# A change to a kernel

A Trainium2 kernel in raw Bass. Each change is traced through the code before it is run; then its result is given, and at the end why.

## The inputs

The reference program's inputs, by name, type and shape:

~~~text
x: float32 [3125, 128]
src: int32 [100000]
dst: int32 [100000]
edge_weight: float32 [100000]
edge_weight1: float32 [100000, 1]
L0_gnn_W1: float32 [128, 128]
L0_gnn_W2: float32 [128, 128]
L0_gnn_w_ih: float32 [384, 256]
L0_gnn_w_hh: float32 [384, 128]
L0_gnn_b_ih: float32 [384]
L0_gnn_b_hh: float32 [384]
L1_gnn_alpha_logits: float32 [4]
L2_gnn_Wq_w: float32 [128, 256]
L2_gnn_Wq_b: float32 [256]
L2_gnn_Wk_w: float32 [128, 256]
L2_gnn_Wk_b: float32 [256]
L2_gnn_Wo_w: float32 [1280, 128]
L2_gnn_Wo_b: float32 [128]
L3_gnn_msg_w1: float32 [257, 128]
L3_gnn_msg_b1: float32 [128]
L3_gnn_msg_w2: float32 [128, 128]
L3_gnn_msg_b2: float32 [128]
L3_gnn_upd_w1: float32 [256, 128]
L3_gnn_upd_b1: float32 [128]
L3_gnn_upd_w2: float32 [128, 128]
L3_gnn_upd_b2: float32 [128]
~~~

## The kernel

This version passes the check below. Parts that the changes do not touch are left out, as marked.

~~~python
import concourse.bass as bass
from concourse import mybir
from contextlib import ExitStack
F32 = mybir.dt.float32
F16 = mybir.dt.float16
BF16 = mybir.dt.bfloat16
I32 = mybir.dt.int32
ALU = mybir.AluOpType
ACT = mybir.ActivationFunctionType
AX = mybir.AxisListType
N = 3125
E = 100000
D = 128
B = 125
NB = N // B
WPB = 10
WIN = (12, 13)
NW = NB * WPB
TE = 128
CT = 7
NT = CT * 128
PAD = 4000
FAR = 100000.0
RANGE_BITS = 10
RANGE = 1 << RANGE_BITS
KW = tuple(n * NB for n in WIN)
KEVEN = KW[1] + 1
SPANS = 128
BLOCKS_AT, COUNTS_AT = 2 * SPANS, 3 * SPANS
HEADS = 2
ORDER = 4
PANELS = 5
# ... lines 33 to 37 left out
CHUNKS = [(c, min(512, N - c)) for c in range(0, N, 512)]
GROUPS = [(g, min(4, NB - g)) for g in range(0, NB, 4)]
class Counter:
    def __init__(self, eng):
        self.eng = eng
# ... lines 43 to 49 left out
        self.eng, self.sem, self.n = eng, sem, 0
# ... lines 51 to 69 left out
    def sb(self, name, shape, dt=F32):
        return self.ctx.enter_context(self.nc.sbuf_tensor(f"{self.name}_{name}", shape, dt))
    def ps(self, name="ps"):
        return self.ctx.enter_context(self.nc.psum_tensor(f"{self.name}_{name}", [128, 8, 512], F32))
    def sem(self, name):
        sem = self.nc.alloc_semaphore(f"{self.name}_{name}")
        self.sems.append(sem)
        return sem
def bc(ap, n):
    return ap.unsqueeze(2).to_broadcast([ap.shape[0], ap.shape[1], n])
SPLIT = ((0, 112), (112, B))
LANDED = 16 * len(SPLIT)
def by_parts(eng, out, in_, sem):
    for p0, p1 in SPLIT:
        eng.dma_start(out[p0:p1], in_[p0:p1]).then_inc(sem, 16)
# ... lines 85 to 90 left out
class Ranges:
    def __init__(self, eng, g, slots):
        self.eng, self.g = eng, g
        regs = [[eng.alloc_register(name=f"range{slots}_{i}_{k}") for k in range(2)] for i in range(slots + 1)]
        self.regs, self.now = regs[:slots], regs[slots]
    def load(self, i, at):
        both = self.eng.value_load(self.g.bounds[0:1, bass.ds(at, 1)], min_val=0, max_val=NT * RANGE)
        for r, val in zip(self.regs[i], (both >> RANGE_BITS, both & (RANGE - 1))):
            self.eng.reg_mov(r, val)
    def range(self, i):
        for r, val in zip(self.now, self.regs[i]):
            self.eng.reg_mov(r, val)
        return [self.eng.snap(r, min_val=0, max_val=E // TE + 1) for r in self.now]
def setup_phase(nc, g, io):
    with Phase(nc, "setup") as ph:
# ... lines 106 to 114 left out
        ones = ph.sb("ones", [128, 128])
# ... lines 116 to 120 left out
        both = ph.sb("both", [128, 4])
        ps = ph.ps()
        s_pad = ph.sem("pad")
        s_in = ph.sem("in")
        s_x = ph.sem("x")
        s_const = ph.sem("const")
        s_f = ph.sem("f")
        s_tr = ph.sem("tr")
# ... lines 129 to 132 left out
        s_row = ph.sem("row")
        s_d = ph.sem("d")
        norm = Norm(ph, g.x, g.h)
        block = ph.ctx.enter_context(nc.Block())
        @block.scalar
        def _(a):
            norm.scalar(a)
        full = E // TE
        rows, tail = full - 128 * (CT - 1), E - full * TE
        @block.sync
        def _(sp):
            by_parts(sp, g.x, io["x"].rearrange("(b p) d -> p b d", p=B), s_x)
            sp.wait_ge(s_pad, 4)
            for r, a in zip(raw, (io["dst"], io["src"], io["w"], io["ea"])):
                sp.dma_start(r[:, 0:CT - 1, :],
                             a[0:128 * (CT - 1) * TE].rearrange("(c q p) -> q c p", q=128, p=TE)).then_inc(s_in, 16)
                sp.dma_start(r[0:rows, CT - 1, :],
                             a[128 * (CT - 1) * TE:full * TE].rearrange("(q p) -> q p", p=TE)).then_inc(s_in, 16)
                sp.dma_start(r[rows:rows + 1, CT - 1, 0:tail],
                             a[full * TE:E].rearrange("(q p) -> q p", q=1)).then_inc(s_in, 16)
        @block.gpsimd
        def _(pool):
# ... lines 155 to 157 left out
            pool.memset(g.ident[:], 0.0).then_inc(s_const, 1)
# ... lines 159 to 169 left out
                          allow_small_or_imprecise_dtypes=True).then_inc(s_const, 1)
            for q in range(2):
                pool.iota(g.win_base[:, q, :], [[-sum(KW), NW // 2]], base=-q * KW[0], channel_multiplier=0,
                          allow_small_or_imprecise_dtypes=True)
            pool.iota(g.block_base[:], [[-B, NB]], base=0, channel_multiplier=0,
                      allow_small_or_imprecise_dtypes=True)
            pool.memset(ones[:], 1.0).then_inc(s_const, 1)
            pool.memset(g.h[:, :, D:D + 1], 1.0).then_inc(s_const, 1)
        @block.tensor
        def _(pe):
            pe.wait_ge(s_const, 12)
            pe.wait_ge(s_in, 192)
            pe.wait_ge(s_f, 2)
            for i, a in enumerate((dst_q, src_q, raw[2], raw[3])):
                for c in range(CT):
                    last = pe.transpose(ps[:, 2 * i + c // 4, (c % 4) * 128:(c % 4) * 128 + 128], a[:, c, :], g.ident[:])
                last.then_inc(s_tr, 1)
# ... lines 187 to 196 left out
            last.then_inc(s_row, 1)
        @block.vector
        def _(v):
# ... lines 200 to 241 left out
            for k in range(3):
                lo, hi = lim[:, 2 * k:2 * k + 1], lim[:, 2 * k + 1:2 * k + 2]
# ... lines 244 to 249 left out
                if k < 2:
                    do(v.tensor_tensor(hi, hi, lo, ALU.subtract))
                    do(v.tensor_scalar(hi, hi, 1.0, None, ALU.max))
                else:
                    do(v.tensor_scalar(hi, hi, 1.0, 0.0, ALU.add, ALU.max))
                do(v.scalar_tensor_tensor(both[:, k:k + 1], lo, float(RANGE), hi, ALU.mult, ALU.add))
# ... lines 256 to 262 stand in the diff
    def __init__(self, ph, x, out):
        self.x, self.out = x, out
        self.xc = ph.sb("norm_xc", [B, NB, D])
# ... lines 266 to 271 left out
        self.s_done = [ph.sem(f"norm{i}") for i in range(2)]
    def wait(self, eng):
        for sem in self.s_done:
            eng.wait_ge(sem, 1)
    def vector(self, v):
# ... lines 277 to 280 left out
        v.tensor_scalar(m[:], m[:], -1.0 / D, None, ALU.mult).then_inc(self.s_mean, 1)
# ... lines 282 to 302 left out
        for b in range(self.SCALED):
            last = a.activation(self.out[:, b, 0:D], self.xc[:, b, :], ACT.Relu, scale=self.r[:, b:b + 1])
        last.then_inc(self.s_done[1], 1)
# ... lines 306 to 324 stand in the diff
            one(2, t + 1, n)
class Counts:
    def __init__(self, eng, g):
        self.eng, self.g = eng, g
# ... lines 329 to 342 stand in the diff
            one(1, n)
            one(2, n)
def build_phase(nc, g, dr, io, w):
    with Phase(nc, "build") as ph:
# ... lines 347 to 352 left out
        adj_t = [ph.sb(f"adj_t{i}", [B, N]) for i in range(2)]
        rowsum = ph.sb("rowsum", [B, NB, NB])
        ps = ph.ps()
# ... lines 356 to 360 left out
        s_weight = ph.sem("weight")
        s_high = ph.sem("high")
        s_low = ph.sem("low")
        s_tr = ph.sem("tr")
        s_moved = [ph.sem(f"moved{i}") for i in range(2)]
        s_n1 = ph.sem("n1")
        s_n1c = ph.sem("n1c")
        s_sum = ph.sem("sum")
        s_adjout = [ph.sem(f"adjout{i}") for i in range(2)]
        s_cntout = [ph.sem(f"cntout{i}") for i in range(2)]
        s_weights = ph.sem("weights")
# ... lines 372 to 378 stand in the diff
        def weight_bank(j):
            return j % 2
        def count_bank(j):
# ... lines 382 to 384 left out
        def in_block(tile, j):
            at = (j // 2) * sum(WIN) + (j % 2) * WIN[0]
            return tile[:, :, at:at + WIN[j % 2]]
        def before(d, j, parity):
# ... lines 389 to 396 stand in the diff
                block_of(pair * 2 + 1, 1, pair)
# ... lines 398 to 404 stand in the diff
        @block.vector
        def _(v):
            spans = Spans(v, g)
            def one(q, e):
                def tile(s, t, n):
                    at = bass.ds(t, 1)
                    v.wait_ge(s_free[s], n)
                    v.tensor_scalar(lanes[s][:], g.key_id[:, 0:128], g.lane[:, at], g.one_w3[:, at],
                                    ALU.is_equal, ALU.mult).then_inc(s_lanes[s], 1)
                    v.tensor_scalar(keys[s][:, 0:KW[q] + q], g.key_id[:, 0:KW[q] + q], g.key[:, at],
                                    g.win_base[:, q, bass.ds(e, 1)], ALU.subtract, ALU.is_equal).then_inc(s_keys[s], 1)
                return tile
            def low(w, j, parity):
                v.wait_ge(s_high, w + 1)
                v.tensor_tensor(in_block(cnt[parity][1], j), in_psum(count_bank(j), j), in_block(cnt[parity][0], j),
                                ALU.subtract).then_inc(s_low, 1)
            def row_sums(f, parity, i):
                at = slice(5 * i, 5 * i + 5)
                last = v.tensor_reduce(rowsum[:, bass.ds(f, 1), at].rearrange("p a k -> p (a k)"),
                                       adj[parity][0:B, at, :], AX.X, ALU.add)
                if i == 4:
                    last.then_inc(s_sum, 1)
# ... lines 427 to 451 stand in the diff
        @block.scalar
        def _(a):
            spans = Spans(a, g)
            def tile(s, t, n):
                a.wait_ge(s_lanes[s], n)
                a.wait_ge(s_free[s], n)
                a.activation(scaled[s][:], half(lanes[s], 1), ACT.Copy,
                             scale=g.w12[:, bass.ds(t, 1)]).then_inc(s_scaled[s], 1)
            def out_of_psum(w, j, parity, d, pair):
                a.wait_ge(s_opened, w + 2)
                if j == 0 and d is not None:
                    a.wait_ge(s_cntout[parity], (pair + 1 - parity) * (2 * LANDED) + 1)
                    a.wait_ge(s_n1, d)
                    a.wait_ge(s_sum, d)
                a.activation(in_block(cnt[parity][0], j), in_psum(count_bank(j), j), ACT.Copy,
                             accum_out=g.winsum[:, bass.ds(w, 1)]).then_inc(s_high, 1)
                a.activation(in_block(adj[parity], j), in_psum(weight_bank(j), j), ACT.Copy).then_inc(s_weight, 1)
            def n1_out(f):
                a.wait_ge(s_n1, f + 2)
                a.activation(g.n1[:, bass.ds(f, 1), :].rearrange("p a k -> p (a k)"), ps[0:B, N1, 0:D + 1],
                             ACT.Copy).then_inc(s_n1c, 1)
            def copy(out, in_):
# ... lines 474 to 496 stand in the diff
        def _(pe):
            counts = Counts(pe, g)
            def one(j):
                def tile(s, n):
                    first = s == 0
# ... lines 502 to 506 left out
                    pe.matmul(ps[:, weight_bank(j), 0:KW[j % 2]], half(lanes[s], 0), keys[s][:, 0:KW[j % 2]],
                              start=first, stop=False, skip_group_check=True)
                    pe.wait_ge(s_scaled[s], n)
                    for i in range(2):
                        last = pe.matmul(ps[:, weight_bank(j), 0:KW[j % 2]], half(scaled[s], i),
                                         keys[s][:, 0:KW[j % 2]], start=False, stop=False, skip_group_check=True)
# ... lines 513 to 523 stand in the diff
                                        g.ident[0:B, 0:B])
                last.then_inc(s_tr, 1)
            def neighbours(f, parity, j):
# ... lines 527 to 533 left out
            def finish(f, parity, j):
                if j == 1:
                    pe.wait_ge(s_weight, f * WPB + WPB)
                if 1 <= j <= NG:
                    transposed_group(f, parity, j - 1)
                if j >= 1:
                    neighbours(f, parity, j)
            def block_of(d, parity, pair):
                for j in range(WPB):
                    w = d * WPB + j
                    if j >= 2 or parity is not None:
                        pe.wait_ge(s_low, w - 1)
                        pe.wait_ge(s_weight, w - 1)
# ... lines 547 to 556 stand in the diff
            for part in range(2):
                pe.sem_inc(s_moved[part], 1)
            blocks(pe, block_of)
            pe.drain().then_inc(s_opened, 1)
            for j in range(1, WPB):
                finish(NB - 1, 0, j)
        @block.sync
        def _(sp):
            load_gate_weights(sp, io, w, s_weights)
            for i in range(2):
                sp.sem_inc(s_adjout[i], 1)
                sp.sem_inc(s_cntout[i], 1)
            def out_of(d, parity):
                sp.wait_ge(s_high, sp.snap(d * WPB + WPB))
                sp.wait_ge(s_low, sp.snap(d * WPB + WPB))
                sp.sem_inc(s_tick, 1)
# ... lines 573 to 583 left out
            for i in range(2):
                sp.wait_ge(s_cntout[i], (NB + 1 - i) // 2 * (2 * LANDED) + 1)
                sp.wait_ge(s_adjout[i], (NB + 1 - i) // 2 * LANDED + 1)
# ... lines 587 to 589 left out
def program(nc, io, out):
    ctx = ExitStack()
    Phase.used.clear()
    with ctx:
        def sb(name, shape, dt=F32):
            return ctx.enter_context(nc.sbuf_tensor(name, shape, dt))
        g, dr, w = Obj(), Obj(), Obj()
        dr.cnt = nc.dram_tensor("cnt_panels", (2, NB, B, N), BF16, kind="Internal").ap()
        dr.adj_t = nc.dram_tensor("adj_rows", (NB, B, N), F32, kind="Internal").ap()
        dr.table = nc.dram_tensor("src_table", (N, D), F32, kind="Internal").ap()
        g.x = sb("x", [B, NB, D])
        g.h = sb("h", [B, NB, D + 1])
        g.ident = sb("ident", [128, 128])
        g.dst = sb("dst", [128, NT])
# ... lines 604 to 610 stand in the diff
        g.deg = sb("deg", [B, NB])
        g.bias_rows = sb("bias_rows", [3, BIAS_MESSAGE + D], BF16)
        with ExitStack() as gates:
# ... lines 614 to 634 left out
def bias_rows(nc, g, io, w, ph):
    n = g.bias_rows.shape[1]
    left, part, kept = (ph.sb(name, [3, n]) for name in ("bias_left", "bias_part", "bias_kept"))
# ... lines 638 to 640 left out
    def run(pool):
        for at, name in ((BIAS_QK, "Wq_b"), (BIAS_QK + HEADS * D, "Wk_b"), (BIAS_MESSAGE, "mb1")):
# ... lines 643 to 649 left out
        for i in range(3):
# ... lines 651 to 654 left out
            do(pool.tensor_scalar(part[:], part[:], g.ident[0:3, i:i + 1], None, ALU.mult))
            do(pool.tensor_copy(kept[:], part[:]) if i == 0 else
               pool.tensor_tensor(kept[:], kept[:], part[:], ALU.add))
        do(pool.tensor_copy(g.bias_rows[:], kept[:]))
    return run
# ... lines 660 to 683 stand in the diff
        if beside:
# ... lines 685 to 772 stand in the diff
        last = pe.transpose(ps[:, bank, j * B:(j + 1) * B], in_(b), ident[0:B, 0:B])
    last.then_inc(sem, 1)
# ... lines 775 to 782 left out
def weights_phase(nc, g, io, w):
    with Phase(nc, "gruw") as ph:
        wih_t = ph.sb("wih_t", [128, 2, 3 * D])
        ps = ph.ps()
        s_tr = ph.sem("tr")
# ... lines 788 to 790 left out
        block = ph.ctx.enter_context(nc.Block())
# ... lines 792 to 831 left out
        def _(a):
            a.wait_ge(s_c, 4)
            a.activation(w.alpha[:], w.alpha[:], ACT.Exp).then_inc(s_c, 1)
def gru_phase(nc, g, w, n2):
    with Phase(nc, "gru") as ph:
# ... lines 837 to 839 left out
        ones = ph.sb("ones", [3, B], BF16)
        ps = ph.ps()
        s_one = ph.sem("one")
        s_tr = ph.sem("tr")
# ... lines 844 to 849 left out
        block = ph.ctx.enter_context(nc.Block())
# ... lines 851 to 854 left out
        def _(pe):
# ... lines 856 to 862 left out
            for b in range(NB):
                at = slice(b * B, (b + 1) * B)
# ... lines 865 to 874 left out
        def _(a):
            for k, (i, b0, n) in enumerate(jobs):
                if k % 2 == 0:
                    a.wait_ge(s_tr, k + 1)
                    a.activation(tr[i][:, b0 * B:(b0 + n) * B], ps[:, k % 8, 0:n * B], ACT.Copy).then_inc(s_c[0], 1)
            for b in range(NB):
                a.wait_ge(s_g, b + 1)
                a.activation(rz[:, b, :], ps[0:B, 2 * (b % 3), 0:2 * D], ACT.Sigmoid).then_inc(s_sig, 1)
            a.wait_ge(s_t, NB)
            a.activation(t[:], t[:], ACT.Tanh).then_inc(s_nn, 1)
# ... lines 885 to 909 left out
        ones = ph.sb("ones", [B, 1])
        onerow = ph.sb("onerow", [3, B], BF16)
        ksum = ph.sb("ksum", [D, HEADS])
        ps = ph.ps()
        s_in = ph.sem("in")
        s_one = ph.sem("one")
        s_wo = ph.sem("wo")
        s_tr = ph.sem("tr")
# ... lines 918 to 929 left out
        norm = Norm(ph, g.x, g.h)
        block = ph.ctx.enter_context(nc.Block())
# ... lines 932 to 934 left out
        def _(sp):
            for i, n in enumerate(("Wq", "Wk")):
                sp.dma_start(wqk[:, i, :], io[n + "_w"]).then_inc(s_in, 16)
            sp.dma_start(a2.wo[:], io["Wo_w"].rearrange("(t p) k -> p t k", p=D)).then_inc(s_wo, 16)
            sp.dma_start(a2.wob[:], io["Wo_b"].rearrange("(a k) -> a k", a=1).to_broadcast([B, D])).then_inc(s_wo, 16)
            sp.wait_ge(s_wo, 32)
# ... lines 941 to 1035 left out
def term_phase(nc, g, dr, a2, k, last_term, panels):
    with Phase(nc, f"term{k}") as ph:
        R = 2
        PER = 5
        CUTS = 0 if last_term else NB // PER
        W = HEADS * D
        NG = len(GROUPS)
# ... lines 1043 to 1048 left out
        row = ph.sb("row", [1, B])
        most = ph.sb("most", [1, 1])
        ps = ph.ps()
        s_most = ph.sem("most")
        s_flag = ph.sem("flag")
        s_tr = ph.sem("tr")
        s_tc = ph.sem("tc")
        s_y = ph.sem("y")
# ... lines 1057 to 1061 left out
        s_row = ph.sem("row")
        s_d = ph.sem("d")
        block = ph.ctx.enter_context(nc.Block())
# ... lines 1065 to 1068 left out
            def _(sp):
                for i in range(EARLY):
                    by_parts(sp, panels.buf[i][:], dr.cnt[0, i, :, :], panels.s_in[i])
# ... lines 1072 to 1119 left out
        def _(pool):
            if k == 0:
                pool.memset(a2.xp[:, :, 0, W:W + 1], 1.0)
# ... lines 1123 to 1170 left out
def count_phase(nc, g, dr, a2, k, panels):
    R = PANELS
    STEPS = NB // R
    W = HEADS * D
    lo = D if k == 0 else 0
# ... lines 1176 to 1178 left out
        ps = ph.ps()
        s_zero = ph.sem("zero")
        s_used = [ph.sem(f"used{i}") for i in range(R)]
        s_added = [ph.sem(f"added{i}") for i in range(R)]
        s_tick = ph.sem("tick")
        block = ph.ctx.enter_context(nc.Block())
        @block.gpsimd
        def _(pool):
            pool.memset(a2.t[:], 0.0).then_inc(s_zero, 1)
        @block.sync
        def _(sp):
            nparts = sp.value_load(a2.nparts[0:1, 0:1], min_val=1, max_val=2)
            for i in range(EARLY, R):
                by_parts(sp, panel[i][:], dr.cnt[0, i, :, :], s_in[i])
            rows = dr.cnt.rearrange("q a p n -> (q a) p n")
            with sp.Fori(1, nparts * STEPS) as step:
                for i in range(R):
                    sp.wait_ge(s_used[i], step)
                    sp.sem_inc(s_tick, 1)
                    by_parts(sp, panel[i][:], rows[bass.ds(step * R + i, 1), :, :]
                             .rearrange("a p n -> p (a n)"), s_in[i])
# ... lines 1200 to 1232 left out
def combine_phase(nc, g, a2, k):
    W = HEADS * D
    with Phase(nc, f"comb{k}") as ph:
# ... lines 1236 to 1238 left out
        ps = ph.ps()
        s_one = ph.sem("one")
        s_at = ph.sem("at")
        s_free = ph.sem("free")
        s_d = ph.sem("d")
        block = ph.ctx.enter_context(nc.Block())
        K = 8
        @block.tensor
        def _(pe):
            pe.wait_ge(s_one, 1)
            for b in range(NB):
                if b >= K:
                    pe.wait_ge(s_free, b - K + 1)
                pe.matmul(ps[0:B, b % K, 0:W], onerow[:], a2.vsum[:], start=True, stop=False, skip_group_check=True)
                for h in range(HEADS):
                    at = slice(h * D, (h + 1) * D)
                    last = pe.matmul(ps[0:B, b % K, at], a2.qs_t[:, h, b * B:(b + 1) * B], a2.kv[:, at], start=False,
                                     stop=True, skip_group_check=True)
                last.then_inc(s_at, 1)
        @block.vector
        def _(v):
# ... lines 1260 to 1270 left out
            for b in range(NB):
                v.wait_ge(s_at, b + 1)
                for h in range(HEADS):
                    at = slice(h * D, (h + 1) * D)
# ... lines 1275 to 1279 left out
def message_table_phase(nc, g, dr, io, a3):
    with Phase(nc, "table") as ph:
# ... lines 1282 to 1284 left out
        ps = ph.ps()
        s_in = ph.sem("in")
        s_one = ph.sem("one")
        s_tr = ph.sem("tr")
# ... lines 1289 to 1292 left out
        norm = Norm(ph, g.x, g.h)
        block = ph.ctx.enter_context(nc.Block())
        @block.sync
        def _(sp):
            sp.dma_start(w1[:], io["mw1"][0:2 * D, :].rearrange("(a p) k -> p a k", p=D)).then_inc(s_in, 16)
            sp.dma_start(a3.q_all[B:B + 1, :, :],
                         io["mw1"][2 * D:2 * D + 1, :].unsqueeze(1).to_broadcast([1, NB, D])).then_inc(s_in, 16)
            sp.wait_ge(s_pc[0], NB)
            by_parts(sp, dr.table.rearrange("(b p) d -> p b d", p=B), src[:], s_out)
            sp.wait_ge(s_out, LANDED)
            sp.wait_ge(s_in, 32)
        @block.tensor
        def _(pe):
# ... lines 1306 to 1312 left out
            for b in range(NB):
# ... lines 1314 to 1318 left out
                pe.matmul(ps[0:B, b % 8, D:2 * D], onerow[:], g.bias_rows[:, BIAS_MESSAGE:BIAS_MESSAGE + D],
                          start=False, stop=True,
                          skip_group_check=True).then_inc(s_p, 1)
        @block.scalar
        def _(a):
            norm.scalar(a)
            for k, (b0, n) in enumerate(GROUPS):
                if k % 2 == 0:
                    a.wait_ge(s_tr, k + 1)
                    a.activation(a3.h_t[:, b0 * B:(b0 + n) * B], ps[:, k, 0:n * B], ACT.Copy).then_inc(s_c[0], 1)
            for b in range(NB):
                a.wait_ge(s_p, b + 1)
                a.activation(src[:, b, :], ps[0:B, b % 8, 0:D], ACT.Copy).then_inc(s_pc[0], 1)
        @block.vector
        def _(v):
            v.memset(onerow[:], 1.0).then_inc(s_one, 1)
            norm.vector(v)
            for k, (b0, n) in enumerate(GROUPS):
                if k % 2 == 1:
                    v.wait_ge(s_tr, k + 1)
                    v.tensor_copy(a3.h_t[:, b0 * B:(b0 + n) * B], ps[:, k, 0:n * B]).then_inc(s_c[1], 1)
            for b in range(NB):
                v.wait_ge(s_pc[0], b + 1)
                v.tensor_copy(a3.q_all[0:B, b, :], ps[0:B, b % 8, D:2 * D]).then_inc(s_pc[1], 1)
def edge_phase(nc, g, dr, a3):
    S = 5
    with Phase(nc, "edge") as ph:
        idx = [ph.sb(f"idx{s}", [128, 1], I32) for s in range(S)]
        rows = [ph.sb(f"rows{s}", [128, D]) for s in range(S)]
# ... lines 1348 to 1351 left out
        ps = ph.ps()
        s_lane = ph.sem("lane")
        s_idx = [ph.sem(f"idx{s}") for s in range(S)]
        s_rows = [ph.sem(f"rows{s}") for s in range(S)]
        s_hot = [ph.sem(f"hot{s}") for s in range(S)]
        s_tr = [ph.sem(f"tr{s}") for s in range(S)]
# ... lines 1358 to 1360 left out
        s_sum = [ph.sem(f"sum{s}") for s in range(S)]
        s_out = ph.sem("out")
        s_tick = ph.sem("tick")
        block = ph.ctx.enter_context(nc.Block())
        SUMS = S
# ... lines 1366 to 1372 stand in the diff
        def _(pool):
            pool.iota(lane_id[:], [[1, B]], base=0, channel_multiplier=0,
# ... lines 1375 to 1381 stand in the diff
                    pool.wait_ge(s_idx[s], n)
                    pool.sem_inc(s_tick, 1)
                    pool.indirect_dma_start(rows[s][:], None, dr.table,
                                            bass.IndirectOffsetOnAxis(ap=idx[s][:], axis=0)).then_inc(s_rows[s], 16)
            with pool.Fori(0, NB) as d:
                tiles(pool, ranges, d, gather)
        @block.vector
# ... lines 1389 to 1395 stand in the diff
                    n = rounds.next()
                    def index(s):
                        v.wait_ge(s_pre[s], n)
                        v.tensor_copy(idx[s][:], g.src_idx[:, bass.ds(t + s, 1)]).then_inc(s_idx[s], 1)
                    index(0)
                    index(1)
                    for s in range(S):
                        at = bass.ds(t + s, 1)
                        v.wait_ge(s_sum[s], n)
                        v.tensor_scalar(hot[s][:, 0:B], lane_id[:], g.dst[:, at], g.block_base[:, bass.ds(d, 1)],
                                        ALU.subtract, ALU.is_equal)
                        v.tensor_copy(hot[s][:, B:B + 1], g.ea[:, at]).then_inc(s_hot[s], 1)
                        if s + 2 < S:
                            index(s + 2)
                tiles(v, ranges, d, one_hot)
        @block.tensor
# ... lines 1412 to 1418 stand in the diff
                pe.sem_inc(s_pre[s], 1)
            with pe.Fori(0, NB) as d:
                def turned(s, n):
                    pe.wait_ge(s_hot[s], n)
                    pe.transpose(ps[0:B + 1, s, 0:128], hot[s][:], g.ident[:]).then_inc(s_tr[s], 1)
                def before_relu(s, n, landed):
# ... lines 1425 to 1428 left out
                    pe.matmul(ps[:, s, 128:256], g.ident[:], rows[s][:], start=False, stop=True).then_inc(s_pre[s], 1)
                def summed(s, n, start=False, stop=False):
                    pe.wait_ge(s_act[s], n)
                    pe.matmul(ps[:, SUMS, 0:B], act[s][:], hot[s][:, 0:B], start=start, stop=stop,
                              skip_group_check=True).then_inc(s_sum[s], 1)
                def messages(t, first):
# ... lines 1435 to 1442 left out
                    for s in range(S):
# ... lines 1444 to 1448 left out
                        if s >= 1:
                            summed(s - 1, n, start=first and s == 1)
                tiles(pe, ranges, d, messages)
                summed(S - 1, pe.snap(rounds.reg), stop=True)
        @block.scalar
# ... lines 1454 to 1460 stand in the diff
                a.activation(a3.agg_t[:, bass.ds(d * B, B)], ps[:, SUMS, 0:B], ACT.Copy).then_inc(s_out, 1)
            def block_of(d, before):
                def steps(t, first):
                    n = rounds.next()
                    def turned(s):
                        a.wait_ge(s_tr[s], n)
                        a.activation(hot_t[s][:], ps[0:B + 1, s, 0:128], ACT.Copy).then_inc(s_hot_t[s], 1)
# ... lines 1468 to 1482 left out
def update_phase(nc, g, io, a3, out):
    with Phase(nc, "upd") as ph:
# ... lines 1485 to 1495 left out
        ps = ph.ps()
        s_in = ph.sem("in")
        s_t = ph.sem("t")
        s_tc = ph.sem("tc")
# ... lines 1500 to 1506 left out
        s_x = ph.sem("x")
        s_out = ph.sem("out")
        block = ph.ctx.enter_context(nc.Block())
        @block.sync
        def _(sp):
            sp.dma_start(mw2[:], io["mw2"]).then_inc(s_in, 16)
            sp.dma_start(mb2[:], io["mb2"].rearrange("(k a) -> k a", a=1)).then_inc(s_in, 16)
            sp.dma_start(uw1[:], io["uw1"].rearrange("(a p) k -> p a k", p=D)).then_inc(s_in, 16)
            sp.dma_start(ub1[:], io["ub1"].rearrange("(k a) -> k a", a=1)).then_inc(s_in, 16)
            sp.dma_start(uw2[:], io["uw2"]).then_inc(s_in, 16)
            sp.dma_start(ub2[:], io["ub2"].rearrange("(a k) -> a k", a=1).to_broadcast([B, D])).then_inc(s_in, 16)
            sp.wait_ge(s_x, 1)
            by_parts(sp, out.rearrange("(b p) d -> p b d", p=B), g.x[:], s_out)
            sp.wait_ge(s_out, LANDED)
        @block.tensor
        def _(pe):
# ... lines 1523 to 1528 left out
            for k, (b0, n) in enumerate(GROUPS):
                at = slice(b0 * B, (b0 + n) * B)
# ... lines 1531 to 1546 left out
        def _(a):
            a.wait_ge(s_in, 96)
            for k, (b0, n) in enumerate(GROUPS):
                a.wait_ge(s_u, k + 1)
                if k >= 2:
                    a.wait_ge(s_o, k - 1)
                a.activation(u[k % 2][:, 0:n * B], ps[:, k % 2, 0:n * B], ACT.Relu, bias=ub1[:]).then_inc(s_uc, 1)
# ... lines 1554 to 1585 left out
        def sb(name, shape, dt=F32):
            return ctx.enter_context(nc.sbuf_tensor(name, shape, dt))
# ... lines 1588 to 1602 left out
        def sb(name, shape, dt=F32):
            return ctx.enter_context(nc.sbuf_tensor(name, shape, dt))
# ... lines 1605 to 1627 left out
        def sb(name, shape, dt=F32):
            return ctx.enter_context(nc.sbuf_tensor(name, shape, dt))
# ... lines 1630 to 1658 left out
~~~

## The check

Each version is built for the chip and then run in the instruction-level simulator with its race detector on. The run must end, and the outputs must be finite and agree with the reference within bounds. A version can fail by a data race, a semaphore race, a deadlock, NaN or inf, wrong values, a read of memory that it has not written, or a refusal by the build. The simulator fills memory that was never written with NaN and refuses most reads of bytes that still belong to an earlier tile.

## Change 1, to the kernel above

~~~diff
--- before.py
+++ after.py
@@ -256,7 +256,13 @@
             do(v.scalar_tensor_tensor(both[:, 3:4], lim[:, 1:2], float(RANGE), lim[:, 3:4], ALU.mult, ALU.add))
             v.memset(t1[:, 0:1], 0.0).then_inc(s_lim, 1)
             v.wait_ge(s_row, 1)
-            v.tensor_copy(g.bounds[:], ps[0:1, 4, 0:512])
+            row = ps[0:1, 4, :]
+            v.tensor_copy(g.spans[0:1, 2:2 + NW].rearrange("a (e q) -> a e q", q=2),
+                          row[:, 0:2 * SPANS].rearrange("a (q e) -> a e q", q=2)[:, 0:NW // 2, :])
+            v.tensor_copy(g.counts[0:1, 0:WPB // 2], row[:, COUNTS_AT:COUNTS_AT + WPB // 2])
+            v.tensor_copy(g.counts[0:1, 8:8 + 144].rearrange("a (p i) -> a p i", i=12)[:, :, 0:WPB],
+                          row[:, COUNTS_AT + WPB // 2:COUNTS_AT + NW // 2].rearrange("a (p i) -> a p i", i=WPB))
+            v.tensor_copy(g.bounds[:], row[:, BLOCKS_AT:BLOCKS_AT + SPANS])
 class Norm:
     SQUARES = 18
     SCALED = 10
@@ -306,19 +312,19 @@
 class Spans:
     def __init__(self, eng, g):
         self.eng, self.g = eng, g
-        self.regs = [[eng.alloc_register(name=f"span{i}_{k}") for k in range(2)] for i in range(4)]
+        self.regs = [eng.alloc_register(name=f"span{i}") for i in range(4)]
         self.now = [eng.alloc_register(name=f"span_now{k}") for k in range(2)]
         self.pairs = Counter(eng)
-    def load(self, i, q, e):
-        both = self.eng.value_load(self.g.bounds[0:1, bass.ds(q * SPANS + e, 1)], min_val=0, max_val=NT * RANGE)
-        lo, end = self.regs[i % 4]
-        self.eng.reg_mov(lo, both >> RANGE_BITS)
-        self.eng.reg_mov(end, (both >> RANGE_BITS) + ((both + 1) & (RANGE - 2)) + 1)
-    def tiles(self, i, w, one):
-        for r, val in zip(self.now, self.regs[i % 4]):
-            self.eng.reg_mov(r, val)
+        eng.load(self.regs, g.spans[0:1, 0:4])
+    def tiles(self, d, j, parity, w, one):
+        i = (j if parity else j + 2) % 4
+        both = self.eng.snap(self.regs[i], min_val=0, max_val=NT * RANGE)
+        self.eng.reg_mov(self.now[0], both >> RANGE_BITS)
+        self.eng.reg_mov(self.now[1], (both >> RANGE_BITS) + ((both + 1) & (RANGE - 2)) + 1)
         lo, end = (self.eng.snap(r, min_val=0, max_val=NT - 2) for r in self.now)
         one(0, lo, w + 1)
+        if i == 3:
+            self.eng.load(self.regs, self.g.spans[0:1, bass.ds(d * WPB + (j + 3), 4)])
         with self.eng.Fori(lo + 1, end, 2) as t:
             n = self.pairs.next()
             one(1, t, n)
@@ -329,14 +335,18 @@
         self.regs = [eng.alloc_register(name=f"count{i}") for i in range(4)]
         self.now = eng.alloc_register(name="count_now")
         self.pairs = Counter(eng)
-    def load(self, i, e):
-        both = self.eng.value_load(self.g.bounds[0:1, bass.ds(COUNTS_AT + e, 1)], min_val=0, max_val=NT * RANGE)
-        for k, n in enumerate((both >> RANGE_BITS, both & (RANGE - 1))):
-            self.eng.reg_mov(self.regs[(i + k) % 4], (n + 1) >> 1)
-    def tiles(self, i, w, one, after_first):
-        self.eng.reg_mov(self.now, self.regs[i % 4])
+        eng.load(self.regs, g.counts[0:1, 0:4])
+    def tiles(self, j, parity, pair, w, one, after_first):
+        turn = j if parity in (None, 1) else j + WPB
+        both = self.eng.snap(self.regs[turn // 2 % 4], min_val=0, max_val=NT * RANGE)
+        n = both & (RANGE - 1) if turn % 2 else both >> RANGE_BITS
+        self.eng.reg_mov(self.now, (n + 1) >> 1)
         pairs = self.eng.snap(self.now, min_val=1, max_val=NT)
         one(0, w + 1)
+        if parity is None and turn in (7, 9):
+            self.eng.load(self.regs, self.g.counts[0:1, 4:8] if turn == 7 else self.g.counts[0:1, 8:12])
+        elif parity is not None and turn in (7, 15, 19):
+            self.eng.load(self.regs, self.g.counts[0:1, bass.ds(pair * 12 + (8 + 4 * ((turn + 1) // 7)), 4)])
         after_first()
         with self.eng.Fori(0, pairs):
             n = self.pairs.next()
@@ -372,7 +382,8 @@
         s_tick = ph.sem("tick")
         block = ph.ctx.enter_context(nc.Block())
         NG = len(GROUPS)
-        OF = [(NG + 1) // 2, NG // 2]
+        MOVES = [[2, 6], [0, 1, 3, 4, 5]]
+        OF = [len(m) for m in MOVES]
         N1_UP_TO = [0, 4, 7, 10, 13, 16, 19, 22, 25, 25]
         SUM_AT = (2, 4, 6, 8, 9)
         TR, N1 = 4, 7
@@ -389,8 +400,6 @@
             if j > 0:
                 return j - 1, parity or 0, d
             return WPB - 1, 1 - (parity or 0), d - 1
-        def turn(j, parity):
-            return j + WPB * (parity or 0)
         def blocks(eng, block_of):
             block_of(0, None, 0)
             with eng.Fori(0, NB // 2) as pair:
@@ -398,7 +407,7 @@
                 block_of(pair * 2 + 2, 0, pair)
         def move(eng, copy, f, parity, pair, part, i):
             b0, n = GROUPS[i]
-            if i < 2:
+            if i == MOVES[part][0]:
                 eng.wait_ge(s_adjout[parity], pair * LANDED + 1)
             eng.wait_ge(s_tr, f * NG + (i + 1))
             copy(adj_t[parity][:, b0 * B:(b0 + n) * B], ps[0:B, TR + i % 3, 0:n * B]).then_inc(s_moved[part], 1)
@@ -427,25 +436,22 @@
             def block_of(d, parity, pair):
                 for j in range(WPB):
                     w, e = d * WPB + j, d * (WPB // 2) + j // 2
-                    spans.tiles(turn(j, parity), w, one(j % 2, e))
-                    spans.load(turn(j, parity) + 2, j % 2, e + 1)
+                    spans.tiles(d, j, parity, w, one(j % 2, e))
                     if parity is not None:
-                        if 1 <= j <= NG and j % 2:
+                        if 1 <= j <= NG and j - 1 in MOVES[0]:
                             move(v, v.tensor_copy, d - 1, 1 - parity, pair, 0, j - 1)
                         if j in SUM_AT:
                             row_sums(d - 1, 1 - parity, SUM_AT.index(j))
                     if j or parity is not None:
                         jb, pb, _ = before(d, j, parity)
                         low(w - 1, jb, pb)
-            for j in range(2):
-                spans.load(j, j, 0)
             v.sem_inc(s_sum, 1)
             blocks(v, block_of)
             low(NW - 1, WPB - 1, 0)
             v.wait_ge(s_weight, NW)
             for i in range(5):
                 row_sums(NB - 1, 0, i)
-            for i in range(0, NG, 2):
+            for i in MOVES[0]:
                 move(v, v.tensor_copy, NB - 1, 0, NB // 2, 0, i)
             v.wait_ge(s_sum, NB + 1)
             v.tensor_reduce(g.wsum_src[:], rowsum[:].rearrange("p f h -> p h f"), AX.X, ALU.add)
@@ -474,23 +480,20 @@
                 return a.activation(out, in_, ACT.Copy)
             def block_of(d, parity, pair):
                 for j in range(WPB):
-                    w, e = d * WPB + j, d * (WPB // 2) + j // 2
-                    spans.tiles(turn(j, parity), w, tile)
+                    w = d * WPB + j
+                    spans.tiles(d, j, parity, w, tile)
                     if j or parity is not None:
                         jb, pb, db = before(d, j, parity)
                         out_of_psum(w - 1, jb, pb, db if parity is not None else None, pair)
                     if parity is not None:
-                        if 1 <= j <= NG and j % 2 == 0:
+                        if 1 <= j <= NG and j - 1 in MOVES[1]:
                             move(a, copy, d - 1, 1 - parity, pair, 1, j - 1)
                         if j == WPB - 1:
                             n1_out(d - 1)
-                    spans.load(turn(j, parity) + 2, j % 2, e + 1)
-            for j in range(2):
-                spans.load(j, j, 0)
             a.sem_inc(s_n1c, 1)
             blocks(a, block_of)
             out_of_psum(NW - 1, WPB - 1, 0, None, None)
-            for i in range(1, NG, 2):
+            for i in MOVES[1]:
                 move(a, copy, NB - 1, 0, NB // 2, 1, i)
             n1_out(NB - 1)
         @block.tensor
@@ -513,11 +516,10 @@
                     last.then_inc(s_free[s], 1)
                 return tile
             def transposed_group(f, parity, i):
-                if i < 3:
-                    part = (0, 0, 1)[i]
-                    pe.wait_ge(s_moved[part], f * OF[part] + 1)
-                else:
-                    pe.wait_ge(s_moved[(i - 3) % 2], f * OF[(i - 3) % 2] + ((i - 3) // 2 + 2))
+                held = i - 3 if i >= 3 else (6, 4, 5)[i]
+                part = 0 if held in MOVES[0] else 1
+                nth = MOVES[part].index(held) + 1 if i >= 3 else 0
+                pe.wait_ge(s_moved[part], f * OF[part] + (nth + 1))
                 b0, n = GROUPS[i]
                 for k in range(n):
                     last = pe.transpose(ps[0:B, TR + i % 3, k * B:(k + 1) * B], adj[parity][0:B, b0 + k, :],
@@ -547,10 +549,7 @@
                     def after_first():
                         if parity is not None:
                             finish(d - 1, 1 - parity, j)
-                    counts.tiles(turn(j, parity), w, one(j), after_first)
-                    if j % 2 == 0:
-                        counts.load(turn(j, parity) + 2, d * (WPB // 2) + (j // 2 + 1))
-            counts.load(0, 0)
+                    counts.tiles(j, parity, pair, w, one(j), after_first)
             pe.sem_inc(s_n1, 1)
             for s in range(SLOTS):
                 pe.sem_inc(s_free[s], 1)
@@ -604,7 +603,9 @@
         g.src_idx = sb("src_idx", [128, NT], I32)
         g.ea = sb("ea", [128, NT])
         g.block_base = sb("block_base", [128, NB])
-        g.bounds = sb("bounds", [1, 4 * SPANS], I32)
+        g.bounds = sb("bounds", [1, SPANS], I32)
+        g.spans = sb("spans", [1, 260], I32)
+        g.counts = sb("counts", [1, 160], I32)
         g.n1 = sb("n1", [B, NB, D + 1])
         g.wsum_src = sb("wsum_src", [B, NB])
         g.winsum = sb("winsum", [128, NW])
@@ -660,24 +661,23 @@
 def spmm_t_phase(nc, g, dr, name, y_in, y, hops, scale=None, alpha=None, aside=None,
                  normed=False):
     R = 5
-    STEPS = NB // R
+    UP = list(range(NB))
+    NG = len(GROUPS)
+    ROWS = [UP[::-1] if h % 2 else UP for h in range(hops)]
+    LAST = [list(range(NG))[::-1] if h % 2 == 0 else list(range(NG)) for h in range(hops)]
+    SPARE = 7
     with Phase(nc, name) as ph:
         rows = [ph.sb(f"rows{i}", [B, N]) for i in range(R)]
-        y_one = [ph.sb(f"y_one{i}", [B, D]) for i in range(R)]
         y_t = ph.sb("y_t", [D, N])
         ps = ph.ps()
         s_row = [ph.sem(f"row{i}") for i in range(R)]
         s_used = [ph.sem(f"used{i}") for i in range(R)]
-        s_one = [ph.sem(f"one{i}") for i in range(R)]
-        s_tick = ph.sem("tick")
         s_sum = ph.sem("sum")
         s_tc = [ph.sem(f"tc{i}") for i in range(2)]
         s_tr = ph.sem("tr")
         s_y = [ph.sem(f"y{i}") for i in range(2)]
         s_x = ph.sem("x")
-        NG = len(GROUPS)
-        CHUNKS_OF = [(len(CHUNKS) + 1 - i) // 2 for i in range(2)]
-        GROUPS_OF = [(NG + 1 - i) // 2 for i in range(2)]
+        OF = [(NG + 1) // 2, NG // 2]
         beside = aside(ph) if aside else None
         norm = Norm(ph, g.x, y_in) if normed else None
         block = ph.ctx.enter_context(nc.Block())
@@ -685,88 +685,94 @@
             @block.gpsimd
             def _(pool):
                 beside(pool)
-        def moved_back(eng, copy, hop, part):
-            eng.wait_ge(s_sum, hop + 1)
-            for k in range(part, len(CHUNKS), 2):
-                c, n = CHUNKS[k]
-                copy(y_t[:, c:c + n], ps[:, k, 0:n]).then_inc(s_tc[part], 1)
-            for k in range(part, NG, 2):
-                b0, n = GROUPS[k]
-                eng.wait_ge(s_tr, hop * NG + (k + 1))
-                if alpha is not None and k < 2:
-                    eng.wait_ge(s_x, hop + 1)
-                copy(y[:, b0:b0 + n, 0:D],
-                     ps[0:B, k, 0:n * D].rearrange("p (a k) -> p a k", k=D)).then_inc(s_y[part], 1)
+        def bank_of_turn(h, i):
+            return SPARE if i == 0 else LAST[h][i - 1]
+        def loads(h, r):
+            per = NB // R
+            turn = ROWS[h].index(r) // R
+            return turn + 1 if h == 0 else per + (h - 1) * (per - 1) + turn
+        def uses(h, r):
+            last = sum(ROWS[i][-1] % R == r % R for i in range(h))
+            return h * (NB // R) + ROWS[h].index(r) // R - last
         @block.sync
         def _(sp):
-            with sp.Fori(0, hops) as hop:
-                with sp.Fori(0, STEPS) as o:
-                    for i in range(R):
-                        sp.wait_ge(s_used[i], sp.snap(hop * STEPS + o + 1))
-                        sp.sem_inc(s_tick, 1)
-                        by_parts(sp, rows[i][:], dr.adj_t[bass.ds(o * R + i, 1), :, :]
-                                 .rearrange("a p n -> p (a n)"), s_row[i])
+            for h in range(hops):
+                for r in ROWS[h]:
+                    if h and ROWS[h].index(r) < R:
+                        continue
+                    if uses(h, r):
+                        sp.wait_ge(s_used[r % R], uses(h, r))
+                    by_parts(sp, rows[r % R][:], dr.adj_t[r, :, :], s_row[r % R])
+        @block.tensor
+        def _(pe):
+            if norm:
+                norm.wait(pe)
+            for h in range(hops):
+                for at, r in enumerate(ROWS[h]):
+                    pe.wait_ge(s_row[r % R], loads(h, r) * LANDED)
+                    order = LAST[h]
+                    if at == 0 and h:
+                        order = LAST[h - 1][-1:] + LAST[h - 1][:-1]
+                    for c in order:
+                        b0, n = GROUPS[c]
+                        if at == 0 and h:
+                            i = LAST[h - 1].index(c) + 1 if c != LAST[h - 1][-1] else 0
+                            pe.wait_ge(s_y[i % 2], (h - 1) * OF[i % 2] + i // 2 + 1)
+                        last = pe.matmul(ps[:, c, 0:n * B], y_in[:, r, 0:D], rows[r % R][:, b0 * B:(b0 + n) * B],
+                                         start=at == 0, stop=at == NB - 1, skip_group_check=True)
+                        if at == NB - 1:
+                            last.then_inc(s_sum, 1)
+                    if at < NB - 1:
+                        last.then_inc(s_used[r % R], 1)
+                for i, k in enumerate(LAST[h]):
+                    b0, n = GROUPS[k]
+                    if i == 0 and h:
+                        pe.wait_ge(s_y[0], (h - 1) * OF[0] + 1)
+                    pe.wait_ge(s_tc[i % 2], h * OF[i % 2] + i // 2 + 1)
+                    for j in range(n):
+                        last = pe.transpose(ps[0:B, bank_of_turn(h, i), j * D:(j + 1) * D],
+                                            y_t[:, (b0 + j) * B:(b0 + j + 1) * B], g.ident[:])
+                    last.then_inc(s_tr, 1)
+        def moved_back(eng, copy, h, part):
+            def turned(i):
+                b0, n = GROUPS[LAST[h][i]]
+                eng.wait_ge(s_tr, h * NG + i + 1)
+                if alpha is not None and i < 2:
+                    eng.wait_ge(s_x, h + 1)
+                copy(y[:, b0:b0 + n, 0:D], ps[0:B, bank_of_turn(h, i), 0:n * D].rearrange("p (a k) -> p a k", k=D),
+                     b0, n).then_inc(s_y[part], 1)
+            mine = list(range(part, NG, 2))
+            for at, i in enumerate(mine):
+                b0, n = GROUPS[LAST[h][i]]
+                eng.wait_ge(s_sum, h * NG + i + 1)
+                copy(y_t[:, b0 * B:(b0 + n) * B], ps[:, LAST[h][i], 0:n * B], None, n).then_inc(s_tc[part], 1)
+                if at >= 2:
+                    turned(mine[at - 2])
+            for i in mine[-2:]:
+                turned(i)
         @block.scalar
         def _(a):
-            def ones(hop, o):
-                for i in range(R):
-                    a.wait_ge(s_used[i], a.snap(hop * STEPS + o + 1))
-                    a.activation(y_one[i][:], y_in[:, bass.ds(o * R + i, 1), 0:D].rearrange("p a k -> p (a k)"),
-                                 ACT.Copy).then_inc(s_one[i], 1)
-            def hop_of(hop):
-                with a.Fori(0, STEPS) as o:
-                    ones(hop, o)
-                moved_back(a, lambda out, in_: a.activation(out, in_, ACT.Copy), hop, 0)
             if norm:
                 norm.scalar(a)
-                norm.wait(a)
-            hop_of(0)
-            if hops > 1:
-                with a.Fori(1, hops) as hop:
-                    for part in range(2):
-                        a.wait_ge(s_y[part], hop * GROUPS_OF[part])
-                    hop_of(hop)
-        @block.tensor
-        def _(pe):
-            for i in range(R):
-                pe.sem_inc(s_used[i], 1)
-            def products(hop, o, first):
-                for i in range(R):
-                    pe.wait_ge(s_row[i], (hop * STEPS + o + 1) * LANDED)
-                    pe.wait_ge(s_one[i], hop * STEPS + o + 1)
-                    for k, (c, n) in enumerate(CHUNKS):
-                        last = pe.matmul(ps[:, k, 0:n], y_one[i][:], rows[i][:, c:c + n], start=first and i == 0,
-                                         stop=False, skip_group_check=True)
-                    last.then_inc(s_used[i], 1)
-            with pe.Fori(0, hops) as hop:
-                products(hop, 0, True)
-                with pe.Fori(1, STEPS) as o:
-                    products(hop, o, False)
-                pe.drain().then_inc(s_sum, 1)
-                for part in range(2):
-                    pe.wait_ge(s_tc[part], (hop + 1) * CHUNKS_OF[part])
-                for k, (b0, n) in enumerate(GROUPS):
-                    for j in range(n):
-                        last = pe.transpose(ps[0:B, k, j * D:(j + 1) * D], y_t[:, (b0 + j) * B:(b0 + j + 1) * B], g.ident[:])
-                    last.then_inc(s_tr, 1)
-                for part in range(2):
-                    pe.wait_ge(s_y[part], (hop + 1) * GROUPS_OF[part])
+            for h in range(hops):
+                moved_back(a, lambda out, in_, b0, n: a.activation(out, in_, ACT.Copy), h, 0)
         @block.vector
         def _(v):
             if norm:
                 norm.vector(v)
                 norm.wait(v)
             if alpha is not None:
-                v.scalar_tensor_tensor(g.x[:], y_in[:, :, 0:D], alpha[:, 0:1], g.x[:], ALU.mult, ALU.add).then_inc(s_x, 1)
-            with v.Fori(0, hops) as hop:
-                moved_back(v, v.tensor_copy, hop, 1)
+                v.scalar_tensor_tensor(g.x[:], y_in[:, :, 0:D], alpha[:, 0:1], g.x[:], ALU.mult,
+                                       ALU.add).then_inc(s_x, 1)
+            for h in range(hops):
+                moved_back(v, lambda out, in_, b0, n: v.tensor_copy(out, in_), h, 1)
                 for part in range(2):
-                    v.wait_ge(s_y[part], (hop + 1) * GROUPS_OF[part])
+                    v.wait_ge(s_y[part], (h + 1) * OF[part])
                 if scale is not None:
                     v.tensor_tensor(y[:, :, 0:D], y[:, :, 0:D], bc(scale, D), ALU.mult)
                 if alpha is not None:
-                    v.wait_ge(s_x, hop + 1)
-                    v.scalar_tensor_tensor(g.x[:], y[:, :, 0:D], alpha[:, bass.ds(hop + 1, 1)], g.x[:], ALU.mult,
+                    v.wait_ge(s_x, h + 1)
+                    v.scalar_tensor_tensor(g.x[:], y[:, :, 0:D], alpha[:, h + 1:h + 2], g.x[:], ALU.mult,
                                            ALU.add).then_inc(s_x, 1)
 def transposed(pe, ps, bank, in_, ident, blocks, sem):
     for j, b in enumerate(blocks):
@@ -1366,7 +1372,7 @@
         def tiles(eng, ranges, d, body):
             lo, hi = ranges.range(0)
             body(lo, True)
-            ranges.load(0, d + (BLOCKS_AT + 1))
+            ranges.load(0, d + 1)
             with eng.Fori(lo + S, hi, S) as t:
                 body(t, False)
         @block.gpsimd
@@ -1375,7 +1381,7 @@
                       allow_small_or_imprecise_dtypes=True).then_inc(s_lane, 1)
             rounds = Counter(pool)
             ranges = Ranges(pool, g, 1)
-            ranges.load(0, BLOCKS_AT)
+            ranges.load(0, 0)
             def gather(t, first):
                 n = rounds.next()
                 for s in range(S):
@@ -1389,7 +1395,7 @@
         def _(v):
             rounds = Counter(v)
             ranges = Ranges(v, g, 1)
-            ranges.load(0, BLOCKS_AT)
+            ranges.load(0, 0)
             v.wait_ge(s_lane, 1)
             with v.Fori(0, NB) as d:
                 def one_hot(t, first):
@@ -1412,7 +1418,7 @@
         def _(pe):
             rounds = Counter(pe)
             ranges = Ranges(pe, g, 1)
-            ranges.load(0, BLOCKS_AT)
+            ranges.load(0, 0)
             so_far = pe.alloc_register()
             for s in range(S):
                 pe.sem_inc(s_sum[s], 1)
@@ -1454,7 +1460,7 @@
         def _(a):
             rounds = Counter(a)
             ranges = Ranges(a, g, 1)
-            ranges.load(0, BLOCKS_AT)
+            ranges.load(0, 0)
             a.sem_inc(s_out, 1)
             def sums_of(d, n):
                 a.wait_ge(s_sum[S - 1], n)
~~~

### Trace

1. The hunks in order.
 - setup: one copy of 512 values into `g.bounds` becomes five lines from PSUM bank 4, partition 0, filling `g.spans`, `g.counts` and a shorter `g.bounds`.
 - `Spans`: four registers, loaded four words at a time.
 - `Counts`: the same, indexed by `turn`, with reloads at certain turns.
 - build: `MOVES` and `OF` change which engine evacuates the transposes in banks 4 to 6 (`s_moved`); the bodies of `block_of` follow.
 - program: `g.bounds` [1,128], `g.spans` [1,260], `g.counts` [1,160].
 - `spmm_t_phase`: static hops, resident rows, bank 7 as spare; semaphores `s_row`, `s_used`, `s_sum`, `s_tc`, `s_tr`, `s_y`, `s_x`.
 - edge: offsets drop `BLOCKS_AT`.

2. Setup copies. `g.spans[0:1, 2:2 + NW]` takes words 2 to 251. Word 2+w with w = 2e+q receives `row[q*128+e]`. Both sides are [1,125,2]. `g.counts` gets words 0 to 4 from e = 0 to 4, then words 8+12p+i for p = 0 to 11 and i = 0 to 9, from e = 5+10p+i. Words 5 to 7, 18, 19, 30, 31 and so on receive nothing in the printed lines. VectorE may read PSUM, and each copy has a single tensor input. `g.bounds` receives row 256 to 383, so the edge phase reading `d + 1` up to 25 is inside it.

3. Span registers. The initial load takes words 0 to 3. Block 0 (`parity` None) uses i = (j+2)%4: j = 0 reads register 2 (word 2, window 0) and j = 1 reads register 3 (window 1). Then i == 3 loads word 4, giving windows 2 to 5. At j = 9, word 12 is loaded, which is window 10.
 Block 1 uses i = j: j = 0 takes window 10. j = 3 loads word 16 (window 14), and j = 7 loads word 20 (windows 18 to 21). Block 2, j = 0, i = 2 takes window 20, and j = 1 loads word 24, window 22.
 The last load, d = 24 and j = 9, takes words 252 to 255 of 260. Words 0, 1 and 252 to 255 enter registers unwritten, but no `snap` uses them. Their bits are int32 and reach no arithmetic. Whether a bare register load of them is refused stays a residual risk.

4. Is `both` stale after the load? `now` is filled before `one(0, lo, w + 1)`, the load changes only `regs`, and the loop limits come from `now`. That closes on `self.eng.reg_mov(self.now[1], ...)`.

5. Count registers, block 0. Registers 0 to 3 hold e = 0 to 3, and turns 0 to 7 read turn//2%4 = 0,0,1,1,2,2,3,3. An even turn takes the high half and an odd turn the low half. Turn 7 loads `g.counts[0:1, 4:8]`, so register 0 is e = 4; turns 8 and 9 read register 0. Turn 9 loads words 8 to 11, which is e = 5 to 8. This is right for block 1.

6. Block 1, pair 0, `parity` 1, turns 0 to 9: registers 0 to 3 hold i = 0 to 3. At turn 7 the offset is 0*12 + 8 + 4*(8//7) = 12, so i = 4 to 7. Turns 8 and 9 read register 0, i = 4. Block 2, `parity` 0, turns 10 to 19: turn//2%4 is 1, 2, 3, 0, 1. Turns 10 to 15 read i = 5, 6, 7. At turn 15 the offset is 8 + 4*(16//7) = 16, giving i = 8 to 11. Turns 16 to 19 read i = 8 and 9. All right so far.

7. Turn 19. Block 3 (pair 1) needs registers 0 to 3 = words 20 to 23, since 8 + 12*1 = 20. The line is `bass.ds(pair * 12 + (8 + 4 * ((turn + 1) // 7)), 4)`. With turn = 19, 20//7 = 2, so the offset is 16 again, not 20. Registers 0 and 1 keep i = 8 and 9 of pair 0 (windows 26 to 29), while registers 2 and 3 are words 18 and 19, never written.

8. What PE does in block 3. At j = 0 to 3 it runs the pair counts of windows 26 to 29 instead of 30 to 33. At j = 4 to 7 it snaps registers 2 and 3, which hold fill bits. The loop `with self.eng.Fori(0, pairs)` then runs a meaningless number of times. VectorE and ScalarE take their trip counts from `g.spans`, which is right. The loop bodies are coupled by `pe.wait_ge(s_scaled[s], n)` on one side and `v.wait_ge(s_free[s], n)` on the other.
 If PE runs more pairs than VectorE makes, it waits for an n that never arrives: VectorE stops in `low` at `v.wait_ge(s_high, w + 1)`, and ScalarE stops in `out_of_psum` at `a.wait_ge(s_opened, w + 2)`, which only PE raises. If it runs fewer, the producers' wait on `s_free` for slots 1 and 2 is short. A NaN fill pattern read as an integer gives a huge high half, or an arbitrary low one, so the first case is expected at j = 4 at the latest. A small mismatch at j = 0 to 3 would first cause tiles to be consumed in the wrong window.

9. Could the mismatch be harmless? The fault repeats for every later pair, and words 12p+18 and 12p+19 are never written. No printed line fills them. The count is used, not merely loaded, so the step closes as a failure.

10. `MOVES`. VectorE takes groups 2 and 6, ScalarE 0, 1, 3, 4, 5. `transposed_group` i = 0 reuses bank 4, held by group 6: it waits for `s_moved[0]` ≥ 2f+1. i = 1 and 2 wait for 5f+1. i = 3 waits for group 0, 5f+2; i = 5 waits for group 2, 2f+2; i = 6 waits for group 3, 5f+4. With the initial increment of 1 these match.

11. `spmm_t_phase`. Hop 0 loads each slot five times. Slot 4 gets four `s_used` increments, since row 24 at `at` = 24 gives none. Hop 1 starts on resident row 24 with `loads` = 5. Row 19 then waits for `uses` = 5+1-1 = 5, reached after row 24 is used in hop 1; its `loads` value is 6, so the wait is 96+96 = 192. At hop 1, `at` = 0, the order is 0, 6, 5, ..., 1. c = 0 waits `s_y[0]` ≥ 1 (turn 0, which holds group 6, hence row 24), and c = 6 waits `s_y[1]` ≥ 1, the turn that used bank 6. Turn i ≥ 1 transposes into bank `LAST[h][i-1]`, whose copy was waited for one turn before. Nothing here precedes the build phase's fault.

12. Weighing. The count reload at turn 19 is certain from block 3 on, and it makes PE disagree with the two producers on trip counts. The forecast is that the run stops, with PE waiting for tiles nobody makes and the others waiting for PE. Alternatives are a refusal of the unwritten words and, less likely, wrong values from mispaired tiles.

Verdict before the run: it deadlocks (chance of passing: 3 in 100).

### Result

The version read memory that it had not written, or went out of bounds.

~~~text
RuntimeError: Attempt to read data for sbuf tensor spans (id: 14) accessed memory that's partially uninitialized
~~~

## Trying a fix

The message refuses a read of `spans` that touches unwritten bytes. It prints no offset. The first such read in code order is `eng.load(self.regs, g.spans[0:1, 0:4])`: setup writes `2:2 + NW`, words 2 to 251, so words 0 and 1 are unwritten. Step 3 left this as a risk. The last reload, at 24*10 + 12, takes words 252 to 255. The four-word loads and padded layouts set this off. Counts has like gaps: words 5 to 7, two after each ten, and 152 onward. A repair can give every padding word a value; filling only the gaps leaves the new copies and loads intact. Step 7's separate slip also needs mending: turns 7, 15 and 19 need offsets 12, 16 and 20, which `turn // 6` gives.

~~~diff
--- before.py
+++ after.py
@@ -263,4 +263,9 @@
             v.tensor_copy(g.counts[0:1, 8:8 + 144].rearrange("a (p i) -> a p i", i=12)[:, :, 0:WPB],
                           row[:, COUNTS_AT + WPB // 2:COUNTS_AT + NW // 2].rearrange("a (p i) -> a p i", i=WPB))
+            v.memset(g.spans[0:1, 0:2], 0)
+            v.memset(g.spans[0:1, 2 + NW:260], 0)
+            v.memset(g.counts[0:1, WPB // 2:8], 0)
+            v.memset(g.counts[0:1, 8:8 + 144].rearrange("a (p i) -> a p i", i=12)[:, :, WPB:12], 0)
+            v.memset(g.counts[0:1, 8 + 144:160], 0)
             v.tensor_copy(g.bounds[:], row[:, BLOCKS_AT:BLOCKS_AT + SPANS])
 class Norm:
@@ -347,5 +352,5 @@
             self.eng.load(self.regs, self.g.counts[0:1, 4:8] if turn == 7 else self.g.counts[0:1, 8:12])
         elif parity is not None and turn in (7, 15, 19):
-            self.eng.load(self.regs, self.g.counts[0:1, bass.ds(pair * 12 + (8 + 4 * ((turn + 1) // 7)), 4)])
+                self.eng.load(self.regs, self.g.counts[0:1, bass.ds(pair * 12 + (8 + 4 * (turn // 6)), 4)])
         after_first()
         with self.eng.Fori(0, pairs):
~~~

Every word of both tables is now written, the memsets touch no word that a copy writes, and no snapped register holds padding. The last count reload takes words 152 to 155 of 160. With offset 20 at turn 19, PE starts block 3 on its own windows, so trip counts agree. Remaining risks are the memset form on int32 and a fault in the new hop code that the earlier stop hid; both look small beside a pass. Chance of passing: 82 in 100.

The patched version passed the check.

The run confirms the two hunks together; neither was run alone, so the run does not prove that `turn // 6` was needed, though the arithmetic says so. The patched version was not run on a chip. The memsets give the padding a value that no `snap` uses, while the offset cures a real miscount. The patch adds no wait, and it keeps the four-word loads.

## Why change 1 failed

The deciding rule is the check's: bytes must be written before a register load reads them, even if the value is never used. Before the change, one copy of 512 values filled all of `g.bounds`, and each `value_load` took a single word of it. The new memsets cover words that no copy writes, so between a memset and a copy there is nothing to order.

For the reported read only the checker objects. Block 0 snaps registers 2 and 3 and then reloads, and the tail words are never snapped, so these memsets supply padding and change no result.

The count reload is a separate fault, with its own rule: a reload must start at the words that the next turns use. At turn 19, `(turn + 1) // 7` gives 2 where the padded layout needs 3. That would give a chip wrong trip counts (not run alone). The old code loaded each count word by its own index, `COUNTS_AT + e`, so it had no such step to miss.

The trace in hindsight. Step 3 found the exact read: "Words 0, 1 and 252 to 255 enter registers unwritten, but no `snap` uses them." It then left a refusal as "a residual risk". It gave weight to whether the value is used, although the check lists a read of memory never written as a failure by itself. Step 5 likewise passed over `g.counts[0:1, 4:8]`, whose words 5 to 7 step 2 had found unwritten.

Step 12 ranked the turn 19 fault first and called the refusal an alternative. The constructor's load runs before block 0, while the wrong count offset first matters in block 3. The offsets and register indices of steps 6 and 7 are right, and that fault is real but later. Step 6 was wrong to call the turn 15 load "i = 8 to 11" and all right: by step 2, i ends at 9 and words 18 and 19 are unwritten, so that load breaks the same rule. Step 8's view that a fill pattern becomes a huge trip count was a guess: under the check such words are refused at their load, before a loop can use them as a count.

To carry over. When single-word reads become four-word register loads over a padded table, compare every loaded range, the first and last included, with the words actually written and with the words that the next turns use. Under this checker an unwritten word fails at the load, whether or not its register is ever used.
